# Splitting the second-layer activation between ScalarE and VectorE, narrowing the Gram product to 123 output partitions, and loading the small weights earlier

A Trainium2 kernel in raw Bass, reviewed for correctness before it was run.

## The reference

~~~python
import numpy as np
import jax
import jax.numpy as jnp
def _softmax(x, axis=-1):
    return jax.nn.softmax(x, axis=axis)
def _gelu(x):
    return jax.nn.gelu(x, approximate=True)
def _silu(x):
    return jax.nn.silu(x)
def _sigmoid(x):
    return jax.nn.sigmoid(x)
def _layernorm(x, axis=-1, eps=1e-05):
    m = jnp.mean(x, axis=axis, keepdims=True)
    v = jnp.var(x, axis=axis, keepdims=True)
    return (x - m) / jnp.sqrt(v + eps)
def _scatter_add(tgt, idx, src, axis=0):
    return tgt.at[idx].add(src)
def _segment_sum(src, seg, n):
    return jax.ops.segment_sum(src, seg, n)
kernel_name = 'mk_dlrm_tower_d1_rec_r8_f8fbd5'
def setup_inputs(seed: int=0):
    np.random.seed(seed)
    _w = jnp.asarray
    def _rec_inputs():
        import jax
        import jax.numpy as jnp
        _tk = jax.random.key(seed)
        ids = jnp.stack([jax.random.randint(jax.random.fold_in(_tk, 200 + f), (512,), 0, v, jnp.int32) for f, v in enumerate([1000, 1250, 12500, 125000, 1250, 1000, 1250, 1250, 1000, 12500, 1250, 12500, 1000, 12500, 12500, 1000, 12500, 12500, 12500, 1000, 1250, 1000, 1250, 1250, 1000, 1250])], axis=1)
        tbl_0 = 0.05 * jax.random.normal(jax.random.fold_in(_tk, 500 + 0), (1000, 128), jnp.float32)
        tbl_1 = 0.05 * jax.random.normal(jax.random.fold_in(_tk, 500 + 1), (1250, 128), jnp.float32)
        tbl_2 = 0.05 * jax.random.normal(jax.random.fold_in(_tk, 500 + 2), (12500, 128), jnp.float32)
        tbl_3 = 0.05 * jax.random.normal(jax.random.fold_in(_tk, 500 + 3), (125000, 128), jnp.float32)
        tbl_4 = 0.05 * jax.random.normal(jax.random.fold_in(_tk, 500 + 4), (1250, 128), jnp.float32)
        tbl_5 = 0.05 * jax.random.normal(jax.random.fold_in(_tk, 500 + 5), (1000, 128), jnp.float32)
        tbl_6 = 0.05 * jax.random.normal(jax.random.fold_in(_tk, 500 + 6), (1250, 128), jnp.float32)
        tbl_7 = 0.05 * jax.random.normal(jax.random.fold_in(_tk, 500 + 7), (1250, 128), jnp.float32)
        tbl_8 = 0.05 * jax.random.normal(jax.random.fold_in(_tk, 500 + 8), (1000, 128), jnp.float32)
        tbl_9 = 0.05 * jax.random.normal(jax.random.fold_in(_tk, 500 + 9), (12500, 128), jnp.float32)
        tbl_10 = 0.05 * jax.random.normal(jax.random.fold_in(_tk, 500 + 10), (1250, 128), jnp.float32)
        tbl_11 = 0.05 * jax.random.normal(jax.random.fold_in(_tk, 500 + 11), (12500, 128), jnp.float32)
        tbl_12 = 0.05 * jax.random.normal(jax.random.fold_in(_tk, 500 + 12), (1000, 128), jnp.float32)
        tbl_13 = 0.05 * jax.random.normal(jax.random.fold_in(_tk, 500 + 13), (12500, 128), jnp.float32)
        tbl_14 = 0.05 * jax.random.normal(jax.random.fold_in(_tk, 500 + 14), (12500, 128), jnp.float32)
        tbl_15 = 0.05 * jax.random.normal(jax.random.fold_in(_tk, 500 + 15), (1000, 128), jnp.float32)
        tbl_16 = 0.05 * jax.random.normal(jax.random.fold_in(_tk, 500 + 16), (12500, 128), jnp.float32)
        tbl_17 = 0.05 * jax.random.normal(jax.random.fold_in(_tk, 500 + 17), (12500, 128), jnp.float32)
        tbl_18 = 0.05 * jax.random.normal(jax.random.fold_in(_tk, 500 + 18), (12500, 128), jnp.float32)
        tbl_19 = 0.05 * jax.random.normal(jax.random.fold_in(_tk, 500 + 19), (1000, 128), jnp.float32)
        tbl_20 = 0.05 * jax.random.normal(jax.random.fold_in(_tk, 500 + 20), (1250, 128), jnp.float32)
        tbl_21 = 0.05 * jax.random.normal(jax.random.fold_in(_tk, 500 + 21), (1000, 128), jnp.float32)
        tbl_22 = 0.05 * jax.random.normal(jax.random.fold_in(_tk, 500 + 22), (1250, 128), jnp.float32)
        tbl_23 = 0.05 * jax.random.normal(jax.random.fold_in(_tk, 500 + 23), (1250, 128), jnp.float32)
        tbl_24 = 0.05 * jax.random.normal(jax.random.fold_in(_tk, 500 + 24), (1000, 128), jnp.float32)
        tbl_25 = 0.05 * jax.random.normal(jax.random.fold_in(_tk, 500 + 25), (1250, 128), jnp.float32)
        _rk = jax.random.fold_in(_tk, 7)
        r_dense_x = -0.000514642 + 1.00011 * jax.random.normal(jax.random.fold_in(_rk, 101), (512, 128), jnp.float32)
        W_top1 = 0.0456912 * jax.random.normal(jax.random.fold_in(_tk, 801), (479, 512), jnp.float32)
        W_top2 = 0.0441942 * jax.random.normal(jax.random.fold_in(_tk, 802), (512, 256), jnp.float32)
        W_top3 = 0.0625 * jax.random.normal(jax.random.fold_in(_tk, 803), (256, 1), jnp.float32)
        b_top1 = jnp.zeros((512,), jnp.float32)
        b_top2 = jnp.zeros((256,), jnp.float32)
        return (r_dense_x, ids, tbl_0, tbl_1, tbl_2, tbl_3, tbl_4, tbl_5, tbl_6, tbl_7, tbl_8, tbl_9, tbl_10, tbl_11, tbl_12, tbl_13, tbl_14, tbl_15, tbl_16, tbl_17, tbl_18, tbl_19, tbl_20, tbl_21, tbl_22, tbl_23, tbl_24, tbl_25, W_top1, b_top1, W_top2, b_top2, W_top3)
    r_dense_x, ids, tbl_0, tbl_1, tbl_2, tbl_3, tbl_4, tbl_5, tbl_6, tbl_7, tbl_8, tbl_9, tbl_10, tbl_11, tbl_12, tbl_13, tbl_14, tbl_15, tbl_16, tbl_17, tbl_18, tbl_19, tbl_20, tbl_21, tbl_22, tbl_23, tbl_24, tbl_25, W_top1, b_top1, W_top2, b_top2, W_top3 = _rec_inputs()
    def _L0_rec_setup():
        import jax, jax.numpy as jnp
        import numpy as np
        F = 26
        D = 128
        B = 2048
        _TRIU_I, _TRIU_J = np.triu_indices(F + 1, k=1)
        _TRIU_I = jnp.asarray(_TRIU_I)
        _TRIU_J = jnp.asarray(_TRIU_J)
        key = jax.random.key(seed)
        k1, k2 = jax.random.split(key)
        sparse_x = jax.random.normal(k1, (B, F, D), dtype=jnp.float32)
        dense_x = jax.random.normal(k2, (B, D), dtype=jnp.float32)
        return {'sparse_x': sparse_x, 'dense_x': dense_x}
    _L0_rec_all = _L0_rec_setup()
    _L0_rec_in = {k: v for k, v in _L0_rec_all.items() if k in ()}
    del _L0_rec_all
    return {'r_dense_x': r_dense_x, 'ids': ids, 'tbl_0': tbl_0, 'tbl_1': tbl_1, 'tbl_2': tbl_2, 'tbl_3': tbl_3, 'tbl_4': tbl_4, 'tbl_5': tbl_5, 'tbl_6': tbl_6, 'tbl_7': tbl_7, 'tbl_8': tbl_8, 'tbl_9': tbl_9, 'tbl_10': tbl_10, 'tbl_11': tbl_11, 'tbl_12': tbl_12, 'tbl_13': tbl_13, 'tbl_14': tbl_14, 'tbl_15': tbl_15, 'tbl_16': tbl_16, 'tbl_17': tbl_17, 'tbl_18': tbl_18, 'tbl_19': tbl_19, 'tbl_20': tbl_20, 'tbl_21': tbl_21, 'tbl_22': tbl_22, 'tbl_23': tbl_23, 'tbl_24': tbl_24, 'tbl_25': tbl_25, 'W_top1': W_top1, 'b_top1': b_top1, 'W_top2': W_top2, 'b_top2': b_top2, 'W_top3': W_top3}
def reference(r_dense_x, ids, tbl_0, tbl_1, tbl_2, tbl_3, tbl_4, tbl_5, tbl_6, tbl_7, tbl_8, tbl_9, tbl_10, tbl_11, tbl_12, tbl_13, tbl_14, tbl_15, tbl_16, tbl_17, tbl_18, tbl_19, tbl_20, tbl_21, tbl_22, tbl_23, tbl_24, tbl_25, W_top1, b_top1, W_top2, b_top2, W_top3):
    import jax
    import jax.numpy as jnp
    def _L0_rec_ref(sparse_x, dense_x):
        import jax, jax.numpy as jnp
        import numpy as np
        F = 26
        D = 128
        B = 2048
        _TRIU_I, _TRIU_J = np.triu_indices(F + 1, k=1)
        _TRIU_I = jnp.asarray(_TRIU_I)
        _TRIU_J = jnp.asarray(_TRIU_J)
        combined = jnp.concatenate([sparse_x, dense_x[:, None, :]], axis=1)
        interact = jnp.einsum('bfd,bgd->bfg', combined, combined)
        return interact[:, _TRIU_I, _TRIU_J]
    e = jnp.stack([tbl_0[ids[:, 0]], tbl_1[ids[:, 1]], tbl_2[ids[:, 2]], tbl_3[ids[:, 3]], tbl_4[ids[:, 4]], tbl_5[ids[:, 5]], tbl_6[ids[:, 6]], tbl_7[ids[:, 7]], tbl_8[ids[:, 8]], tbl_9[ids[:, 9]], tbl_10[ids[:, 10]], tbl_11[ids[:, 11]], tbl_12[ids[:, 12]], tbl_13[ids[:, 13]], tbl_14[ids[:, 14]], tbl_15[ids[:, 15]], tbl_16[ids[:, 16]], tbl_17[ids[:, 17]], tbl_18[ids[:, 18]], tbl_19[ids[:, 19]], tbl_20[ids[:, 20]], tbl_21[ids[:, 21]], tbl_22[ids[:, 22]], tbl_23[ids[:, 23]], tbl_24[ids[:, 24]], tbl_25[ids[:, 25]]], axis=1)
    z = _L0_rec_ref(e, r_dense_x)
    z = z.reshape(z.shape[0], -1)
    h = jnp.concatenate([z, r_dense_x], axis=1)
    h = jnp.maximum(h @ W_top1 + b_top1, 0.0)
    h = jnp.maximum(h @ W_top2 + b_top2, 0.0)
    y = h @ W_top3
    return y
_drawn_inputs = setup_inputs
def setup_inputs(seed=0):
    import zlib
    import numpy as np
    out = dict(_drawn_inputs(seed))
    spreads = {'b_top1': (0.0, 0.1), 'b_top2': (0.0, 0.1)}
    factors = {}
    for name, (base, spread) in spreads.items():
        noise = np.random.default_rng([zlib.crc32(name.encode()), seed]).standard_normal(out[name].shape)
        drawn = base * np.exp(spread * noise) if base else spread * noise
        out[name] = jnp.asarray(drawn.astype(out[name].dtype))
    for name, factor in factors.items():
        out[name] = (out[name] * factor).astype(out[name].dtype)
    return out
~~~

## The kernel before

This version passed the check below.

~~~python
from contextlib import ExitStack
import concourse.bass as bass
from concourse import mybir
F32 = mybir.dt.float32
F32R = mybir.dt.float32r
I32 = mybir.dt.int32
ALU = mybir.AluOpType
ACT = mybir.ActivationFunctionType
P = 128
B, D = 512, 128
FIELDS = 26
VECS = FIELDS + 1
QUAD = 32
TILES = B // P
PICKED = [0, 5, 8, 12, 15, 19, 21]
SMALL = 1000
ROWS_EACH = 8
SP_ROWS = SMALL // ROWS_EACH
PARTS = 2
GATHERED = [f for f in range(FIELDS) if f not in PICKED]
K = len(PICKED)
ORDER = [FIELDS] + PICKED + GATHERED
AHEAD = K + 1
BLOCKS = [list(range(k, min(k + 4, VECS))) for k in range(AHEAD, VECS, 4)]
NB = len(BLOCKS)
FIRST = ([("lookup", k) for k in range(3)] + [("block", 0), ("lookup", 3), ("block", 1), ("block", 2), ("lookup", 4), ("block", 3)]
         + [("lookup", k) for k in range(5, K - 1)] + [("block", k) for k in range(4, NB)] + [("lookup", K - 1)])
GROUP = P // QUAD
GROUPS = P // GROUP
STEPS = (VECS + GROUP - 1) // GROUP
COLS = STEPS * GROUP
SPARE = QUAD - VECS
XROWS = GROUP * SPARE * STEPS
FILL = 8
FILLS = GROUPS // FILL
BY_DVE = ROWS_EACH - 1
WARM = 10
TP = 3
N1, N2 = 512, 256
C1, C2 = N1 // P, N2 // P
def build(nc, x_t, ids, picked_ids, picked_tables, tables, w1, b1, w2, b2, w3, out):
    ids_v = ids.rearrange("(p t) f -> p t f", t=TILES)
    with ExitStack() as ctx:
        def sb(name, shape, dt=F32):
            return ctx.enter_context(nc.sbuf_tensor(name, shape, dt))
        def pb(name, shape):
            return ctx.enter_context(nc.psum_tensor(name, shape, F32))
        def sem(name):
            return ctx.enter_context(nc.semaphore(name))
        row_no = sb("row_no", [P, ROWS_EACH])
        last_row = sb("last_row", [P, 1])
        off = sb("off", [P, 2, B])
        ids_all = sb("ids_all", [P, K, B], I32)
        tbl = sb("tbl", [P, K, ROWS_EACH, D])
        hot = sb("hot", [P, 2, ROWS_EACH, B], F32R)
        part = sb("part", [P, 2, PARTS, ROWS_EACH, D], F32R)
        found = sb("found", [D, AHEAD, B])
        ident = sb("ident", [P, P])
        idx = sb("idx", [P, 2, FIELDS], I32)
        rows = sb("rows", [P, VECS - AHEAD, D])
        xt = sb("xt", [D, P, QUAD])
        zt = sb("zt", [P, STEPS, P])
        w1_sb = sb("w1_sb", [P, STEPS, N1])
        w2_sb = sb("w2_sb", [P, C1, N2])
        w3_sb = sb("w3_sb", [P, C2])
        b1_sb = sb("b1_sb", [P, C1])
        b2_sb = sb("b2_sb", [P, C2])
        h1 = sb("h1", [P, C1, P])
        h2 = sb("h2", [P, C2, P])
        y_sb = sb("y_sb", [P, TILES])
        tp = pb("tp", [P, TP, 4, P])
        gram = pb("gram", [P, 2, FILL, P])
        ps2 = pb("ps2", [P, 4, P])
        def lookup_bank(k):
            return gram[:, (k + K) % 2, 0:4, :].rearrange("d a b -> d (a b)")
        def chunk(c):
            return gram[:, c // 2, 4 * (c % 2), :]
        s_pool = sem("pool_cleared")
        s_zero = sem("ident_zeroed")
        s_ident = sem("ident_ready")
        s_no = sem("row_no_ready")
        s_pad = sem("pads_zeroed")
        s_ids = [sem(f"picked_ids_in_{k}") for k in range(K)]
        s_tbl = [sem(f"picked_table_in_{k}") for k in range(K)]
        s_hot = sem("one_hot_ready")
        s_off = sem("distance_ready")
        s_last = sem("last_one_hot_ready")
        s_hi = sem("high_part_ready")
        s_lo = sem("low_part_ready")
        s_look = sem("looked_up")
        s_found = sem("found_copied")
        s_idx = [sem(f"idx_in_{i}") for i in range(2)]
        s_dense = sem("dense_in")
        s_spare = sem("spare_rows_in")
        s_rows = [sem(f"rows_in_{k}") for k in range(NB)]
        s_w1 = sem("w1_in")
        s_w2 = sem("w2_in")
        s_tr = [sem(f"transposed_{k}") for k in range(NB)]
        s_warm = sem("warmed_up")
        s_xt = sem("xt_blocks_ready")
        s_xp = sem("xt_picked_ready")
        s_gram = sem("gram_ready")
        s_za = sem("z_copied_act")
        s_zv = sem("z_copied_dve")
        s_l1 = sem("layer1_ready")
        s_h1 = sem("h1_ready")
        s_l2 = sem("layer2_ready")
        s_h2 = sem("h2_ready")
        s_l3 = sem("layer3_ready")
        s_y = sem("y_ready")
        s_out = sem("out_written")
        block = ctx.enter_context(nc.Block())
        gathers = [16 * len(blk) for blk in BLOCKS]
        def xt_block(eng, copy, t, k):
            blk = BLOCKS[k]
            eng.wait_ge(s_tr[k], t + 2)
            copy(xt[:, :, blk[0]:blk[-1] + 1], tp[:, k % TP, 0:len(blk), :].rearrange("d f b -> d b f")
                 ).then_inc(s_xt, 1)
        def z_copies(copy, f, samples, done):
            b0 = GROUP * FILL * f
            for s in samples:
                for q in range(GROUP):
                    last = copy(
                        zt[QUAD * q:QUAD * q + VECS, :, b0 + s:b0 + GROUP * FILL:GROUP].rearrange("p j g -> p g j"),
                        gram[QUAD * s:QUAD * s + VECS, f % 2, :, s * COLS + q:(s + 1) * COLS:GROUP])
            last.then_inc(done, 1)
        def picked_id_loads(eng, k):
            eng.dma_start(ids_all[:, k, :],
                          picked_ids[k:k + 1, :].to_broadcast([P, B])).then_inc(s_ids[k], 16)
        def picked_table_loads(eng, k):
            eng.dma_start(tbl[0:SP_ROWS, k],
                          picked_tables[k].rearrange("(p c) d -> p c d", c=ROWS_EACH)).then_inc(s_tbl[k], 16)
        def spare_rows(eng, t):
            n = SPARE * STEPS
            for q in range(GROUP):
                eng.dma_start(zt[QUAD * q + VECS:QUAD * (q + 1), :, :],
                              x_t[n * q:n * (q + 1), t, :].rearrange("(i j) b -> i j b", j=STEPS)
                              ).then_inc(s_spare, 16)
        @block.sync
        def _(sp):
            def row_ids(t):
                sp.dma_start(idx[:, t % 2, :], ids_v[:, t, :]).then_inc(s_idx[t % 2], 16)
            row_ids(0)
            picked_table_loads(sp, 0)
            for k in range(1, K):
                picked_id_loads(sp, k)
                picked_table_loads(sp, k)
            row_ids(1)
            sp.dma_start(found[:, 0, :], x_t[0:D].rearrange("d t b -> d (t b)")).then_inc(s_dense, 16)
            for t in range(1, TILES):
                if t + 1 < TILES:
                    for k in range(NB):
                        sp.wait_ge(s_rows[k], gathers[k] * t)
                    row_ids(t + 1)
                if t == 1:
                    spare_rows(sp, 0)
                    for j in range(STEPS):
                        sp.dma_start(w1_sb[:, j, :], w1[:, j, :]).then_inc(s_w1, 16)
                    sp.dma_start(w2_sb[:, :, :], w2.rearrange("(c p) n -> p c n", p=P)).then_inc(s_w2, 16)
                    sp.dma_start(w3_sb[:, :], w3).then_inc(s_w2, 16)
                    sp.dma_start(b1_sb[:, :], b1).then_inc(s_w2, 16)
                    sp.dma_start(b2_sb[:, :], b2).then_inc(s_w2, 16)
                sp.wait_ge(s_l1, C1 * t)
                spare_rows(sp, t)
            sp.wait_ge(s_y, TILES + 1)
            sp.dma_start(out.rearrange("(p t) o -> p (t o)", t=TILES), y_sb[:, :]).then_inc(s_out, 16)
            sp.wait_ge(s_out, 16)
        @block.gpsimd
        def _(pool):
            pool.iota(row_no[:, :], [[1, ROWS_EACH]], base=0, channel_multiplier=ROWS_EACH,
                      allow_small_or_imprecise_dtypes=True).then_inc(s_no, 1)
            pool.iota(last_row[:, :], [[1, 1]], base=1 - ROWS_EACH, channel_multiplier=-ROWS_EACH,
                      allow_small_or_imprecise_dtypes=True).then_inc(s_no, 1)
            pool.memset(ident[:, :], 0.0).then_inc(s_zero, 1)
            pool.wait_ge(s_zero, 1)
            pool.affine_select(out=ident[:, :], in_=ident[:, :], compare_op=ALU.not_equal, fill=1.0,
                               base=0, pattern=[[-1, P]], channel_multiplier=1).then_inc(s_ident, 1)
            with pool.Fori(0, TILES // 2) as pair:
                for i in range(2):
                    t = 2 * pair + i
                    pool.wait_ge(s_idx[i], 16 * pair + 16)
                    for k, blk in enumerate(BLOCKS):
                        pool.wait_ge(s_tr[k], t + 1)
                        pool.sem_inc(s_pool, 1)
                        for p in blk:
                            f = ORDER[p]
                            pool.indirect_dma_start(
                                rows[:, p - AHEAD, :], None, tables[f][:, :],
                                bass.IndirectOffsetOnAxis(ap=idx[:, i, f:f + 1], axis=0),
                            ).then_inc(s_rows[k], 16)
        @block.scalar
        def _(act):
            def copy(dst, src):
                return act.activation(dst, src, ACT.Copy)
            def high_part(k):
                act.wait_ge(s_tbl[k], 16)
                if k >= 2:
                    act.wait_ge(s_look, k - 1)
                copy(part[0:SP_ROWS, k % 2, 0], tbl[0:SP_ROWS, k]).then_inc(s_hi, 1)
            def last_one_hot(k):
                act.wait_ge(s_ids[k], 16)
                act.activation(off[0:SP_ROWS, k % 2, :], ids_all[0:SP_ROWS, k, :], ACT.Square,
                               bias=last_row[0:SP_ROWS, :]).then_inc(s_off, 1)
                act.wait_ge(s_off, k + 1)
                if k >= 2:
                    act.wait_ge(s_look, k - 1)
                act.activation(hot[0:SP_ROWS, k % 2, BY_DVE, :], off[0:SP_ROWS, k % 2, :], ACT.Relu,
                               bias=1.0, scale=-1.0).then_inc(s_last, 1)
            picked_id_loads(act, 0)
            act.wait_ge(s_no, 2)
            act.sem_inc(s_h1, 1)
            act.sem_inc(s_y, 1)
            for k in range(2):
                last_one_hot(k)
                high_part(k)
            for what, k in FIRST:
                if what == "block":
                    xt_block(act, copy, 0, k)
                    continue
                act.wait_ge(s_look, k + 1)
                if k == K - 1:
                    copy(xt[:, :, K], lookup_bank(k)[:, 0:P]).then_inc(s_xp, 1)
                copy(found[:, k + 1, :], lookup_bank(k)).then_inc(s_found, 1)
                if k == K - 2:
                    act.wait_ge(s_found, K - 1)
                    act.wait_ge(s_dense, 16)
                    copy(xt[:, :, 0:K].rearrange("d b k -> d k b"), found[:, 0:K, 0:P])
                if k + 2 < K:
                    high_part(k + 2)
                    last_one_hot(k + 2)
            act.wait_ge(s_found, K)
            act.wait_ge(s_dense, 16)
            act.wait_ge(s_w2, 64)
            def ahead(t):
                copy(xt[:, :, 0:AHEAD].rearrange("d b k -> d k b"),
                     found[:, :, bass.ds(t * P, P)]).then_inc(s_xp, 1)
            def tile(t, last):
                for f in range(FILLS):
                    act.wait_ge(s_gram, FILLS * t + (f + 1))
                    z_copies(copy, f, (0, 1), s_za)
                if not last:
                    ahead(t + 1)
                for c in range(C1):
                    act.wait_ge(s_l1, C1 * t + (c + 1))
                    act.activation(h1[:, c, :], chunk(c), ACT.Relu, bias=b1_sb[:, c:c + 1]).then_inc(s_h1, 1)
                act.wait_ge(s_l2, t + 1)
                for c in range(C2):
                    act.activation(h2[:, c, :], ps2[:, c, :], ACT.Relu, bias=b2_sb[:, c:c + 1]).then_inc(s_h2, 1)
                act.wait_ge(s_l3, t + 1)
                copy(y_sb[:, bass.ds(t, 1)], ps2[:, C2, 0:1]).then_inc(s_y, 1)
            with act.Fori(0, TILES - 1) as t:
                tile(t, False)
            tile(TILES - 1, True)
        @block.vector
        def _(dve):
            dve.memset(xt[:, :, VECS:QUAD], 0.0).then_inc(s_pad, 1)
            dve.wait_ge(s_no, 1)
            def one_hot(k):
                dve.wait_ge(s_ids[k], 16)
                if k >= 2:
                    dve.wait_ge(s_look, k - 1)
                for c in range(BY_DVE):
                    made = dve.tensor_scalar(hot[0:SP_ROWS, k % 2, c, :], ids_all[0:SP_ROWS, k, :],
                                             row_no[0:SP_ROWS, c:c + 1], None, ALU.is_equal)
                    if c in (BY_DVE // 2, BY_DVE - 1):
                        made.then_inc(s_hot, 1)
            def low_part(k):
                dve.wait_ge(s_hi, k + 1)
                dve.tensor_tensor(part[0:SP_ROWS, k % 2, 1], tbl[0:SP_ROWS, k], part[0:SP_ROWS, k % 2, 0],
                                  ALU.subtract).then_inc(s_lo, 1)
            def z_fills(t):
                for f in range(FILLS):
                    dve.wait_ge(s_gram, FILLS * t + (f + 1))
                    z_copies(dve.tensor_copy, f, (2, 3), s_zv)
            def tile(t):
                dve.wait_ge(s_gram, FILLS * t)
                for k in range(NB):
                    xt_block(dve, dve.tensor_copy, t, k)
                dve.wait_ge(s_l1, C1 * t)
                z_fills(t)
            for k in range(K):
                one_hot(k)
                low_part(k)
            z_fills(0)
            with dve.Fori(1, TILES) as t:
                tile(t)
        @block.tensor
        def _(pe):
            for k in range(NB):
                pe.sem_inc(s_tr[k], 1)
            def lookup(k):
                i = k % 2
                if k >= 2:
                    pe.wait_ge(s_found, k - 1)
                for n, ready in enumerate((s_hi, s_lo)):
                    pe.wait_ge(ready, k + 1)
                    for c in range(ROWS_EACH):
                        if n == 0 and c in (0, BY_DVE // 2 + 1):
                            pe.wait_ge(s_hot, 2 * k + (1 if c == 0 else 2))
                        if n == 0 and c == BY_DVE:
                            pe.wait_ge(s_last, k + 1)
                        last = pe.matmul(lookup_bank(k), part[0:SP_ROWS, i, n, c, :], hot[0:SP_ROWS, i, c, :],
                                         start=n == 0 and c == 0, stop=n == PARTS - 1 and c == ROWS_EACH - 1)
                last.then_inc(s_look, 1)
            def transposes(t, k, follows):
                pe.wait_ge(s_rows[k], gathers[k] * t + gathers[k])
                if k >= TP:
                    pe.wait_ge(s_xt, NB * t + (k - TP + 1))
                elif follows:
                    pe.wait_ge(s_xt, NB * t)
                for i, p in enumerate(BLOCKS[k]):
                    last = pe.transpose(tp[:, k % TP, i, :], rows[:, p - AHEAD, :], ident[:, :])
                last.then_inc(s_tr[k], 1)
            def products(t, f):
                if f >= 2:
                    for done in (s_za, s_zv):
                        pe.wait_ge(done, FILLS * t + (f - 1))
                else:
                    pe.wait_ge(s_h1, C1 * t + 1)
                for g in range(FILL):
                    b0 = (f * FILL + g) * GROUP
                    last = pe.matmul(
                        gram[:, f % 2, g, 0:GROUP * COLS].rearrange("p (s v) -> p s v", s=GROUP),
                        xt[:, b0:b0 + GROUP, :].rearrange("d s v -> d (s v)"),
                        xt[:, b0:b0 + GROUP, 0:COLS], start=True, stop=True)
                last.then_inc(s_gram, 1)
            def layer1(c):
                for j in range(STEPS):
                    last = pe.matmul(chunk(c), w1_sb[:, j, c * P:(c + 1) * P], zt[:, j, :],
                                     start=j == 0, stop=j == STEPS - 1)
                last.then_inc(s_l1, 1)
            def layer2(t, j):
                pe.wait_ge(s_h1, C1 * t + (j + 2))
                for c in range(C2):
                    last = pe.matmul(ps2[:, c, :], w2_sb[:, j, c * P:(c + 1) * P], h1[:, j, :],
                                     start=j == 0 and c == 0, stop=j == C1 - 1, skip_group_check=True)
                if j == C1 - 1:
                    last.then_inc(s_l2, 1)
            def layer3(t):
                pe.wait_ge(s_h2, C2 * t + C2)
                for c in range(C2):
                    last = pe.matmul(ps2[:, C2, 0:1], h2[:, c, :], w3_sb[:, c:c + 1],
                                     start=c == 0, stop=c == C2 - 1)
                last.then_inc(s_l3, 1)
            def open_products(t):
                pe.wait_ge(s_xt, NB * t + NB)
                pe.wait_ge(s_xp, t + 1)
                products(t, 0)
            def layers(t, following):
                steps = iter(following)
                for _ in range(TP):
                    next(steps, None)
                pe.wait_ge(s_spare, 16 * GROUP * t + 16 * GROUP)
                for done in (s_za, s_zv):
                    pe.wait_ge(done, FILLS * t + FILLS)
                layer1(0)
                layer1(1)
                pe.wait_ge(s_y, t + 1)
                for j in range(2, C1):
                    layer2(t, j - 2)
                    layer1(j)
                    next(steps, None)
                layer2(t, C1 - 2)
                layer2(t, C1 - 1)
                for _ in steps:
                    pass
            pe.wait_ge(s_ident, 1)
            for n in range(WARM):
                last = pe.matmul(ps2[:, n % 4, :], ident[:, :], ident[:, :], start=True, stop=True)
            last.then_inc(s_warm, 1)
            for what, k in FIRST:
                if what == "lookup":
                    lookup(k)
                else:
                    transposes(0, k, False)
            pe.wait_ge(s_pad, 1)
            pe.wait_ge(s_warm, 1)
            pe.wait_ge(s_found, K - 1)
            open_products(0)
            pe.wait_ge(s_found, K)
            products(0, 1)
            pe.wait_ge(s_w1, 16 * STEPS)
            pe.wait_ge(s_w2, 64)
            with pe.Fori(0, TILES - 1) as t:
                for f in range(2, FILLS):
                    products(t, f)
                layers(t, (transposes(t + 1, k, True) for k in range(NB)))
                open_products(t + 1)
                layer3(t)
                products(t + 1, 1)
            for f in range(2, FILLS):
                products(TILES - 1, f)
            layers(TILES - 1, ())
            layer3(TILES - 1)
def pair_rows():
    row = {}
    for i in range(VECS):
        for j in range(i + 1, VECS):
            row[i, j] = len(row)
    pairs = len(row)
    nothing = pairs + D
    out = [[nothing] * STEPS for _ in range(P)]
    for q in range(GROUP):
        for r in range(QUAD):
            for j in range(STEPS):
                b = GROUP * j + q
                if r >= VECS:
                    out[QUAD * q + r][j] = pairs + min((q * SPARE + r - VECS) * STEPS + j, D)
                elif r < b < VECS:
                    out[QUAD * q + r][j] = row[min(ORDER[r], ORDER[b]), max(ORDER[r], ORDER[b])]
    return out
def kernel(**inputs):
    import numpy as np
    import concourse.bacc as bacc
    from concourse.bass_utils import run_bass_kernel_spmd as run
    nc = bacc.Bacc("TRN2", target_bir_lowering=False, num_devices=1)
    arrays = {}
    def give(name, a):
        arrays[name] = np.ascontiguousarray(a)
        return nc.dram_tensor(name, a.shape, mybir.dt.from_np(arrays[name].dtype), kind="ExternalInput").ap()
    w1 = np.asarray(inputs["W_top1"])
    padded = np.concatenate([w1, np.zeros((1, N1), w1.dtype)])
    ids, x = np.asarray(inputs["ids"]), np.asarray(inputs["r_dense_x"])
    args = [
        give("x_t", np.concatenate([x, np.zeros((B, XROWS - D), x.dtype)], 1).reshape(P, TILES, XROWS).transpose(2, 1, 0)),
        give("ids", ids),
        give("picked_ids", ids.reshape(P, TILES, FIELDS)[:, :, PICKED].transpose(2, 1, 0).reshape(K, B)),
        give("picked_tables", np.stack([np.asarray(inputs[f"tbl_{f}"]) for f in PICKED])),
        {f: give(f"tbl_{f}", inputs[f"tbl_{f}"]) for f in GATHERED},
        give("w1", padded[np.array(pair_rows())]),
        give("b1", np.asarray(inputs["b_top1"]).reshape(C1, P).T),
        give("w2", inputs["W_top2"]),
        give("b2", np.asarray(inputs["b_top2"]).reshape(C2, P).T),
        give("w3", np.asarray(inputs["W_top3"]).reshape(C2, P).T),
    ]
    out = nc.dram_tensor("y", (B, 1), F32, kind="ExternalOutput").ap()
    build(nc, *args, out)
    return run(nc, [arrays], core_ids=[0]).results[0]["y"]
~~~

## The change

The change shortens the tail of each tile. The two 128-column halves of the second layer are signalled separately, so that ScalarE applies bias and ReLU to the first half as soon as it is complete while VectorE does the second half with one `tensor_scalar`. The Gram matmul drops the five unused stationary columns at the end (`FIRSTS = P - QUAD + VECS`, 123). The w3 and bias loads move ahead of the big weights under their own semaphore, `s_small`, so ScalarE no longer waits for w2.

~~~diff
--- before.py
+++ after.py
@@ -27,8 +27,9 @@
          + [("lookup", k) for k in range(5, K - 1)] + [("block", k) for k in range(4, NB)] + [("lookup", K - 1)])
 GROUP = P // QUAD
 GROUPS = P // GROUP
 STEPS = (VECS + GROUP - 1) // GROUP
+FIRSTS = P - QUAD + VECS
 COLS = STEPS * GROUP
 SPARE = QUAD - VECS
 XROWS = GROUP * SPARE * STEPS
 FILL = 8
@@ -94,8 +95,9 @@
         s_spare = sem("spare_rows_in")
         s_rows = [sem(f"rows_in_{k}") for k in range(NB)]
         s_w1 = sem("w1_in")
         s_w2 = sem("w2_in")
+        s_small = sem("w3_and_biases_in")
         s_tr = [sem(f"transposed_{k}") for k in range(NB)]
         s_warm = sem("warmed_up")
         s_xt = sem("xt_blocks_ready")
         s_xp = sem("xt_picked_ready")
@@ -104,9 +106,9 @@
         s_zv = sem("z_copied_dve")
         s_l1 = sem("layer1_ready")
         s_h1 = sem("h1_ready")
         s_l2 = sem("layer2_ready")
-        s_h2 = sem("h2_ready")
+        s_h2 = [sem("h2_by_act_ready"), sem("h2_by_dve_ready")]
         s_l3 = sem("layer3_ready")
         s_y = sem("y_ready")
         s_out = sem("out_written")
         block = ctx.enter_context(nc.Block())
@@ -146,8 +148,10 @@
                 picked_id_loads(sp, k)
                 picked_table_loads(sp, k)
             row_ids(1)
             sp.dma_start(found[:, 0, :], x_t[0:D].rearrange("d t b -> d (t b)")).then_inc(s_dense, 16)
+            for to, small in ((w3_sb, w3), (b1_sb, b1), (b2_sb, b2)):
+                sp.dma_start(to[:, :], small).then_inc(s_small, 16)
             for t in range(1, TILES):
                 if t + 1 < TILES:
                     for k in range(NB):
                         sp.wait_ge(s_rows[k], gathers[k] * t)
@@ -156,11 +160,8 @@
                     spare_rows(sp, 0)
                     for j in range(STEPS):
                         sp.dma_start(w1_sb[:, j, :], w1[:, j, :]).then_inc(s_w1, 16)
                     sp.dma_start(w2_sb[:, :, :], w2.rearrange("(c p) n -> p c n", p=P)).then_inc(s_w2, 16)
-                    sp.dma_start(w3_sb[:, :], w3).then_inc(s_w2, 16)
-                    sp.dma_start(b1_sb[:, :], b1).then_inc(s_w2, 16)
-                    sp.dma_start(b2_sb[:, :], b2).then_inc(s_w2, 16)
                 sp.wait_ge(s_l1, C1 * t)
                 spare_rows(sp, t)
             sp.wait_ge(s_y, TILES + 1)
             sp.dma_start(out.rearrange("(p t) o -> p (t o)", t=TILES), y_sb[:, :]).then_inc(s_out, 16)
@@ -229,9 +230,9 @@
                     high_part(k + 2)
                     last_one_hot(k + 2)
             act.wait_ge(s_found, K)
             act.wait_ge(s_dense, 16)
-            act.wait_ge(s_w2, 64)
+            act.wait_ge(s_small, 48)
             def ahead(t):
                 copy(xt[:, :, 0:AHEAD].rearrange("d b k -> d k b"),
                      found[:, :, bass.ds(t * P, P)]).then_inc(s_xp, 1)
             def tile(t, last):
@@ -242,11 +243,10 @@
                     ahead(t + 1)
                 for c in range(C1):
                     act.wait_ge(s_l1, C1 * t + (c + 1))
                     act.activation(h1[:, c, :], chunk(c), ACT.Relu, bias=b1_sb[:, c:c + 1]).then_inc(s_h1, 1)
-                act.wait_ge(s_l2, t + 1)
-                for c in range(C2):
-                    act.activation(h2[:, c, :], ps2[:, c, :], ACT.Relu, bias=b2_sb[:, c:c + 1]).then_inc(s_h2, 1)
+                act.wait_ge(s_l2, C2 * t + 1)
+                act.activation(h2[:, 0, :], ps2[:, 0, :], ACT.Relu, bias=b2_sb[:, 0:1]).then_inc(s_h2[0], 1)
                 act.wait_ge(s_l3, t + 1)
                 copy(y_sb[:, bass.ds(t, 1)], ps2[:, C2, 0:1]).then_inc(s_y, 1)
             with act.Fori(0, TILES - 1) as t:
                 tile(t, False)
@@ -271,20 +271,27 @@
             def z_fills(t):
                 for f in range(FILLS):
                     dve.wait_ge(s_gram, FILLS * t + (f + 1))
                     z_copies(dve.tensor_copy, f, (2, 3), s_zv)
+            def second_h2(t):
+                dve.wait_ge(s_l2, C2 * t + C2)
+                dve.tensor_scalar(h2[:, 1, :], ps2[:, 1, :], b2_sb[:, 1:2], 0.0, ALU.add, ALU.max
+                                  ).then_inc(s_h2[1], 1)
             def tile(t):
                 dve.wait_ge(s_gram, FILLS * t)
                 for k in range(NB):
                     xt_block(dve, dve.tensor_copy, t, k)
+                second_h2(t - 1)
                 dve.wait_ge(s_l1, C1 * t)
                 z_fills(t)
             for k in range(K):
                 one_hot(k)
                 low_part(k)
             z_fills(0)
+            dve.wait_ge(s_small, 48)
             with dve.Fori(1, TILES) as t:
                 tile(t)
+            second_h2(TILES - 1)
         @block.tensor
         def _(pe):
             for k in range(NB):
                 pe.sem_inc(s_tr[k], 1)
@@ -319,10 +326,10 @@
                     pe.wait_ge(s_h1, C1 * t + 1)
                 for g in range(FILL):
                     b0 = (f * FILL + g) * GROUP
                     last = pe.matmul(
-                        gram[:, f % 2, g, 0:GROUP * COLS].rearrange("p (s v) -> p s v", s=GROUP),
-                        xt[:, b0:b0 + GROUP, :].rearrange("d s v -> d (s v)"),
+                        gram[0:FIRSTS, f % 2, g, 0:GROUP * COLS].rearrange("p (s v) -> p s v", s=GROUP),
+                        xt[:, b0:b0 + GROUP, :].rearrange("d s v -> d (s v)")[:, 0:FIRSTS],
                         xt[:, b0:b0 + GROUP, 0:COLS], start=True, stop=True)
                 last.then_inc(s_gram, 1)
             def layer1(c):
                 for j in range(STEPS):
@@ -333,12 +340,13 @@
                 pe.wait_ge(s_h1, C1 * t + (j + 2))
                 for c in range(C2):
                     last = pe.matmul(ps2[:, c, :], w2_sb[:, j, c * P:(c + 1) * P], h1[:, j, :],
                                      start=j == 0 and c == 0, stop=j == C1 - 1, skip_group_check=True)
-                if j == C1 - 1:
-                    last.then_inc(s_l2, 1)
+                    if j == C1 - 1:
+                        last.then_inc(s_l2, 1)
             def layer3(t):
-                pe.wait_ge(s_h2, C2 * t + C2)
+                pe.wait_ge(s_h2[0], t + 1)
+                pe.wait_ge(s_h2[1], t + 1)
                 for c in range(C2):
                     last = pe.matmul(ps2[:, C2, 0:1], h2[:, c, :], w3_sb[:, c:c + 1],
                                      start=c == 0, stop=c == C2 - 1)
                 last.then_inc(s_l3, 1)
@@ -379,9 +387,10 @@
             open_products(0)
             pe.wait_ge(s_found, K)
             products(0, 1)
             pe.wait_ge(s_w1, 16 * STEPS)
-            pe.wait_ge(s_w2, 64)
+            pe.wait_ge(s_w2, 16)
+            pe.wait_ge(s_small, 48)
             with pe.Fori(0, TILES - 1) as t:
                 for f in range(2, FILLS):
                     products(t, f)
                 layers(t, (transposes(t + 1, k, True) for k in range(NB)))
~~~

## The check

The check is the build for the chip, then a run in the instruction-level simulator with its race detector on. The run must end, and the outputs must be finite and agree with the reference within bounds. The ways it can end:

A. it passes
B. a data race: two accesses to the same memory (SBUF, PSUM or DRAM) that nothing orders, a PSUM bank conflict among them
C. a semaphore race: a wait that different increments can meet, or an increment or clear that is not ordered with a wait and can change what the wait sees
D. deadlock or hang: instructions wait on each other for ever, whether the build finds the cycle, the simulator stops, or the run times out
E. NaN or inf turns up in an output or on the way
F. wrong values: finite, but they differ from the reference by more than the check allows
G. a read of memory that was never written or still holds another tile's data, or an access out of bounds
H. the build refuses the kernel: no space, an operand or instruction that the hardware rules do not allow, or a check of the builder such as low-precision accumulation
I. the chip stops the program with an error

## The review, before the run

**Gram product, 123 partitions.** `FIRSTS` is 128 − 32 + 27 = 123. The last quadrant read by `z_copies` is `QUAD * s:QUAD * s + VECS` with s = 3, so rows 96 to 122. Rows 123 to 127 are never read as Gram results. `chunk(c)` reads all 128 rows, but `layer1` rewrites them with `start=j == 0`. The pads of `xt` are still zeroed and ordered by `s_pad`. Safe.

**Small loads.** Three DMAs add 16 each to `s_small`. ScalarE, VectorE and TensorE all wait for 48, the full total. `s_w2` has one DMA and a wait for 16. `b1_sb`, `b2_sb` and `w3_sb` are covered before first use. Safe.

**Counts.** `s_l2` rises by 2 per tile, only from TensorE. ScalarE waits for `C2 * t + 1` and VectorE for `C2 * t + C2`. `second_h2` runs for tiles 0, 1, 2 inside the loop and 3 after it, so `s_h2[1]` reaches 4, as `layer3(3)` needs. `s_h2[0]` also reaches 4. Each of these semaphores has one incrementing engine.

**Deadlock.** VectorE reaches `second_h2(t - 1)` only after all five `xt_block` copies of tile t. Every transpose those copies need is issued before the last `layer2` step. `layer3(t)` then needs only that VectorE instruction and ScalarE's. No cycle.

**h2 reuse.** VectorE overwrites `h2[:, 1, :]` after `s_l2` of tile t. TensorE issues that tile's `layer2` after `layer3(t-1)` and after waiting on `s_y`. Safe.

**Numerics.** Add `b2_sb[:, 1:2]`, then max with 0.0, equals the ReLU it replaces.

**ps2, the doubtful place.** `ps2 = pb("ps2", [P, 4, P])` holds 4 × 128 × 4 = 2048 bytes per partition, exactly one PSUM bank. Both layer-2 halves and the layer-3 column sit in it, on all four quadrants.

Before the change, `s_l2` rose once, after the last matmul of c = 1, so TensorE had finished with the bank when ScalarE read it. Now the increment is inside the loop over c. At j = 3 the c = 0 matmul raises `s_l2` to 2t + 1, and TensorE goes straight on to c = 1, which writes `ps2[:, 1, :]`.

ScalarE passes `act.wait_ge(s_l2, C2 * t + 1)` at that moment and reads `ps2[:, 0, :]`. Nothing orders that read against the c = 1 write. The bytes differ, but bank and partitions are the same.

There is a second unordered pair. VectorE reads `ps2[:, 1, :]` at 2t + 2 with no order against ScalarE's read of `ps2[:, 0, :]`, again in the same bank and quadrants. The Trainium skill's PSUM page states that two engines on one bank and quadrant collide even at disjoint columns, and that two reads count.

The rest of the kernel keeps to bank discipline. `chunk(c)` puts each layer-1 chunk in its own bank. ScalarE and VectorE split the Gram copies by quadrant, (0, 1) and (2, 3). `pe.wait_ge(s_y, t + 1)` stands before `layer2`, although byte overlap alone would not need it there: `layer3`'s wait on h2 already follows the previous y copy in ScalarE's order. The new handoff breaks this discipline in every tile, first in tile 0.

A detector that checks banks, by ordering or by overlap in time, should report TensorE's write against ScalarE's read. The kernel passes only if the detector compares bytes alone, since the values would be right.

Least trust: the per-half `last.then_inc(s_l2, 1)` together with ScalarE's wait for `C2 * t + 1`.

Chances: A 22%, B 69%, C 2%, D 2%, E 1%, F 1%, G 1%, H 2%, I 0%.

Forecast: B

## The result

The version failed with a data race.

~~~text
PsumBankConflict: PSUM bank conflict (core 0): Activation READ(ps2) and the earlier PE WRITE(ps2) both use PSUM bank 7, partitions 0-31, and nothing orders them: the earlier instruction is PE instruction #228 and engine Activation is only synchronized with PE instructions through #227. Two engines may not access one 2048-byte PSUM bank within the same 32-partition quadrant at the same time, reads included and whether or not their bytes overlap (here partitions 0-127 on PE and 0-127 on Activation): the bank is one single-ported RAM per partition and the hardware does not arbitrate. On trn2 the NEFF runs to completion and NRT reports TRAINIUM_NC_ERROR_TYPE_PSUM_COLLISION (NRT_EXEC_COMPLETED_WITH_ERR, code 1004), a colliding read can return corrupted data and a colliding Activation or DVE write is mostly dropped; measured for every pairing of a PE write, an Activation read or write and a DVE read or write in one block, clean across quadrants and across banks. Order the two with a semaphore wait, or put them on different banks. (neuron-cc's scheduler fences such pairs, in a pass concourse does not run; Tile serializes the accesses to each PSUM bank.)
Prior Instruction I-1037 :  PE Matmult out=[dt.float32@ps2_set+128:[[512, 128], [1, 128]]] in=[dt.float32@h1_set+384:[[512, 128], [1, 128]], dt.float32@w2_sb_set+896:[[1024, 128], [1, 128]]] start_tensor_calc=False stop_tensor_calc=True tile_size=(128, 128) tile_position=(0, 0)  update:S[layer2_ready]++1
Current Instruction I-437 : ACT Activation wait:S[layer2_ready]>=R[Activation_tmp_434] out=[dt.float32@h2_set:[[256, 128], [1, 128]]] in=[dt.float32@ps2_set:[[512, 128], [1, 128]], dt.float32@b2_sb_set:[[2, 128], [1, 1]], 1, 0] func=ActivationFunctionType.Relu  update:S[h2_by_act_ready]++1
~~~

## The repair

A later version passed the same check. Against the failing version:

~~~diff
--- before.py
+++ after.py
@@ -107,7 +107,7 @@
         s_l1 = sem("layer1_ready")
         s_h1 = sem("h1_ready")
         s_l2 = sem("layer2_ready")
-        s_h2 = [sem("h2_by_act_ready"), sem("h2_by_dve_ready")]
+        s_h2 = sem("h2_ready")
         s_l3 = sem("layer3_ready")
         s_y = sem("y_ready")
         s_out = sem("out_written")
@@ -244,8 +244,9 @@
                 for c in range(C1):
                     act.wait_ge(s_l1, C1 * t + (c + 1))
                     act.activation(h1[:, c, :], chunk(c), ACT.Relu, bias=b1_sb[:, c:c + 1]).then_inc(s_h1, 1)
-                act.wait_ge(s_l2, C2 * t + 1)
-                act.activation(h2[:, 0, :], ps2[:, 0, :], ACT.Relu, bias=b2_sb[:, 0:1]).then_inc(s_h2[0], 1)
+                act.wait_ge(s_l2, t + 1)
+                for c in range(C2):
+                    act.activation(h2[:, c, :], ps2[:, c, :], ACT.Relu, bias=b2_sb[:, c:c + 1]).then_inc(s_h2, 1)
                 act.wait_ge(s_l3, t + 1)
                 copy(y_sb[:, bass.ds(t, 1)], ps2[:, C2, 0:1]).then_inc(s_y, 1)
             with act.Fori(0, TILES - 1) as t:
@@ -272,25 +273,18 @@
                 for f in range(FILLS):
                     dve.wait_ge(s_gram, FILLS * t + (f + 1))
                     z_copies(dve.tensor_copy, f, (2, 3), s_zv)
-            def second_h2(t):
-                dve.wait_ge(s_l2, C2 * t + C2)
-                dve.tensor_scalar(h2[:, 1, :], ps2[:, 1, :], b2_sb[:, 1:2], 0.0, ALU.add, ALU.max
-                                  ).then_inc(s_h2[1], 1)
             def tile(t):
                 dve.wait_ge(s_gram, FILLS * t)
                 for k in range(NB):
                     xt_block(dve, dve.tensor_copy, t, k)
-                second_h2(t - 1)
                 dve.wait_ge(s_l1, C1 * t)
                 z_fills(t)
             for k in range(K):
                 one_hot(k)
                 low_part(k)
             z_fills(0)
-            dve.wait_ge(s_small, 48)
             with dve.Fori(1, TILES) as t:
                 tile(t)
-            second_h2(TILES - 1)
         @block.tensor
         def _(pe):
             for k in range(NB):
@@ -341,11 +335,10 @@
                 for c in range(C2):
                     last = pe.matmul(ps2[:, c, :], w2_sb[:, j, c * P:(c + 1) * P], h1[:, j, :],
                                      start=j == 0 and c == 0, stop=j == C1 - 1, skip_group_check=True)
-                    if j == C1 - 1:
-                        last.then_inc(s_l2, 1)
+                if j == C1 - 1:
+                    last.then_inc(s_l2, 1)
             def layer3(t):
-                pe.wait_ge(s_h2[0], t + 1)
-                pe.wait_ge(s_h2[1], t + 1)
+                pe.wait_ge(s_h2, C2 * t + C2)
                 for c in range(C2):
                     last = pe.matmul(ps2[:, C2, 0:1], h2[:, c, :], w3_sb[:, c:c + 1],
                                      start=c == 0, stop=c == C2 - 1)
~~~

## Which parts matter

Each of these was run through the same check:

- only the part of the repair at lines 283 to 283 (from `second_h2(t - 1)`) of the failing version: failed with a data race, as before
- only the part of the repair at lines 290 to 293 (from `dve.wait_ge(s_small, 48)`) of the failing version: failed with a data race, as before
- the repair without its part at lines 275 to 278 (from `def second_h2(t):`) of the failing version: passed the check

## Why

`ps2` is `[P, 4, P]` in fp32: 4 × 128 × 4 = 2048 bytes per partition, exactly one PSUM bank. Both layer-2 halves lie in it on all 128 partitions.

Before the change, `s_l2` rose once per tile, on the last matmul of the `for c in range(C2)` loop at `j == C1 - 1`. ScalarE's wait for `t + 1` therefore meant that TensorE had finished both halves. The change moved `last.then_inc(s_l2, 1)` inside the loop over c and gave ScalarE

`act.wait_ge(s_l2, C2 * t + 1)`

The c = 0 matmul meets that wait. TensorE then goes on to c = 1, which writes `ps2[:, 1, :]`, while ScalarE may be reading `ps2[:, 0, :]`. No semaphore orders the two.

The tool's message shows exactly this pair. The PE output is `ps2_set+128`, its weights start at `w2_sb_set+896` = 3 × 256 + 128, and its moving operand at `h1_set+384` = 3 × 128. That is j = 3, c = 1. The reader is the activation on `ps2_set` with offset 0.

Counting only matmuls and transposes gives the trip:
- Before the loop: warm-up 10, lookups 7 × 16 = 112, transposes 19, products 8 + 8, which makes 157.
- In tile 0: products 16 (173), three transpose blocks 12 (185), `layer1(0)` and `layer1(1)` 14 (199).
- `layer2` j = 0 with `layer1(2)` and a block of 4: 212. `layer2` j = 1 with `layer1(3)` and a block of 3: 224. `layer2` j = 2: 226.
- `layer2` j = 3: c = 0 is 227 and c = 1 is 228.

The message says Activation is synchronized "through #227" and conflicts with "#228". On this count the conflict is in tile 0.

The repair moves the increment back below the c loop, restores `act.wait_ge(s_l2, t + 1)`, and lets ScalarE do both halves with one `s_h2`. The wait is then met by the c = 1 matmul, the last write to the bank before the read. TensorE's next write there, `layer3`, waits for `C2 * t + C2` on `s_h2`, a count that ScalarE reaches after both reads. This is a cure, since the two accesses are really ordered. The price is the engine split and the early start of the first half.

The runs of parts agree. Removing the in-loop call `second_h2(t - 1)` alone, or making the edit around `dve.wait_ge(s_small, 48)` alone, leaves the TensorE and ScalarE lines as they were, and the race remains. Leaving the uncalled `def second_h2(t):` in the repaired code passes. `FIRSTS`, the early small loads and `s_small` stay in the passing version, so they are not the fault.

The TensorE and ScalarE parts were not run by themselves. Nor does a run settle the second pair, VectorE's read of `ps2[:, 1, :]` against ScalarE's read of `ps2[:, 0, :]`. By the rule in the message it is also unordered, so restoring the single increment, with the waits on `s_l2` changed to match, while keeping the split would probably expose it (not run).

Keeping the split by moving one half to another bank (not run) would need a reused bank. `tp` takes 3 banks, `gram` 4 and `ps2` 1, all eight. Where an earlier matmul or transpose has left the `has_written` bits of its new columns set, the moved half would also need its own start flag, because in `layer2` only `j == 0 and c == 0` sets one.

## On a chip

Yes, when the two accesses overlap in time: the Trainium skill's PSUM page says a TensorE write and a ScalarE read on one bank and quadrant raise `PSUM_COLLISION` (status 1004) even at disjoint columns, and that colliding reads mostly return wrong data. How often they would overlap in this kernel is not shown; no chip run of it appears.

## The review in hindsight

The review was right, in letter and in place. The deciding step was sizing the buffer, "2048 bytes per partition, exactly one PSUM bank", and then asking what the early increment still leaves in flight: "Nothing orders that read against the c = 1 write. The bytes differ, but bank and partitions are the same." The tool named this pair, and the review's "first in tile 0" agrees with the instruction count.

The review also supported the reading from the existing code: `pe.wait_ge(s_y, t + 1)` stands before `layer2` although byte overlap does not call for it, so the kernel already ordered by bank. That makes its 22% for a detector that compares bytes alone rather generous.

The second pair it named, VectorE's read against ScalarE's, was neither confirmed nor refuted, because the message reports one conflict, between TensorE and ScalarE. Two items it called safe, the 123-partition product and the small loads with the waits of ScalarE and TensorE on `s_small`, remain in the version that passed.

## What to carry to other kernels

When a completion signal is split so that a consumer may start on half a PSUM tile, compute the tile's bytes per partition and see which 2 KiB bank each half lies in. If the halves share a bank and a 32-partition quadrant, the producer's next write must be ordered against the consumer's read, even though no byte is shared. The PSUM page of the Trainium skill extends the same rule to two engines that only read, so splitting one bank's evacuation by columns between ScalarE and VectorE needs different quadrants, different banks or an order between them.
